# A change to a kernel

A Trainium2 kernel in Tile for eight cores. Each change is traced through the code before it is run; then its result is given, and at the end why.

## The inputs

From the reference program:

~~~python
kernel_name = 'mk_adj_preln_d4_adj_r2_753952'
~~~

The reference program's inputs, by name, type and shape, before any split over the cores:

~~~text
x: bfloat16 [1354, 256]
adj: bfloat16 [1354, 1354]
L0_gnn_Wq: bfloat16 [256, 256]
L0_gnn_bq: bfloat16 [256]
L0_gnn_Wk: bfloat16 [256, 256]
L0_gnn_bk: bfloat16 [256]
L0_gnn_Wv: bfloat16 [256, 256]
L0_gnn_bv: bfloat16 [256]
L1_gnn_W_sa: bfloat16 [256, 256]
L1_gnn_a_sa: bfloat16 [1, 512]
L1_gnn_W_gcnb: bfloat16 [256, 256]
L1_gnn_b_gcnb: bfloat16 [256]
L1_gnn_Wa: bfloat16 [1, 512]
L1_gnn_ba: bfloat16 [1]
L1_gnn_Wb: bfloat16 [1, 512]
L1_gnn_bb: bfloat16 [1]
L2_gnn_W: bfloat16 [256, 256]
L2_gnn_b: bfloat16 [256]
L3_gnn_W: bfloat16 [256, 256]
L3_gnn_U: bfloat16 [256, 256]
~~~

## The kernel

This version passes the check below. Parts that the changes do not touch are left out, as marked.

~~~python
import numpy as np
import ml_dtypes
import concourse.bass as bass
from concourse import mybir
BF = mybir.dt.bfloat16
F32 = mybir.dt.float32
AF = mybir.ActivationFunctionType
OP = mybir.AluOpType
AX = mybir.AxisListType
N, D, NC = 1354, 256, 8
Q = 170
NT = (96, 74)
WT = (96, 80)
NCH = (6, 5)
C0 = (0, 6)
C = 11
BIG = 1.0e30
VW = 258
BANKS = ((0, 3), (3, 3), (6, 3), (9, 2))
TBANKS = (((0, 5), (5, 5), (10, 1)), ((0, 6), (6, 5)))
ALL = [list(range(NC))]
def input_shard_spec():
    return {}
# ... lines 24 to 37 left out
def kernel(tc, ins, outs):
    with tc.manual_schedule():
        _body(tc, ins, outs)
def _body(tc, ins, outs):
# ... lines 42 to 50 left out
    def within(v, lo, hi):
        return nc.s_assert_within(v, lo, hi, skip_runtime_bounds_check_because=why)
# ... lines 53 to 55 left out
    with tc.sbuf_pool(name="sb", bufs=1) as sb, tc.psum_pool(name="ps", bufs=1) as ps:
        def S(shape, dt, name):
            return sb.tile(shape, dt, name=name)
        def bank(name, dt=F32):
            return ps.tile([128, 512 if dt == F32 else 1024], dt, name=name, tag="st", bufs=5)
        def small(name, dt=F32):
            return ps.tile([128, 512 if dt == F32 else 1024], dt, name=name, tag="sm", bufs=3)
# ... lines 63 to 66 left out
        W = {}
        def wtile(nm):
            W[nm] = S([128, 2, D], BF, nm + "_s")
        def loadw(nm, eng):
            if nm not in W:
                wtile(nm)
            eng.dma_start(out=W[nm][:], in_=ins[nm][:, :].rearrange("(k p) f -> p k f", p=128))
        def loadr(nm, n, eng):
            W[nm] = S([1, n], BF, nm + "_s")
            src = ins[nm]
            src = src[:].unsqueeze(0) if len(src.shape) == 1 else src[:, :]
            eng.dma_start(out=W[nm][:], in_=src)
# ... lines 79 to 85 left out
        act.activation(warm_act[:, 0:1], warm_src[0:1, 0:1], AF.Exp)
        def warm(n, cols=512):
            w = small("warm")
            for _ in range(n):
                pe.matmul(w[:, 0:cols], warm_src[:, 0:128], warm_src[:, 0:cols], start=True, stop=True)
        loadw("L0_gnn_Wv", act)
        ident = S([128, 128], BF, "ident")
        onesb = S([128, 176], BF, "onesb")
# ... lines 94 to 119 left out
        ht = {i: S([128, 2, 176], BF, f"ht{i}") for i in (0, 1, 3)}
        gh = [[S([128, NCH[t], VW if i in (0, 3) else D], BF, f"gh{i}{t}") for t in range(2)] for i in range(4)]
        vn = {i: S([96, 2, D], BF, f"vn{i}") for i in (0, 3)}
        gt0 = [S([128, 2, NC, WT[t]], BF, f"gta{t}") for t in range(2)]
        gt3 = [S([128, 2, NC, WT[t]], BF, f"gtd{t}") for t in range(2)]
# ... lines 125 to 141 left out
        with tc.collective(replica_groups=ALL, sems=16, shared_outs=shared) as cc:
            sem = list(cc.sems)
            nsem = [0]
            def send(dst, src, pattern, acquire, **sizes):
                s = sem[nsem[0]]
                nsem[0] += 1
                kw = {"sizes": sizes} if sizes else {}
                inc = cc.remote_dma_broadcast_einops(dst, src, remote_sem=s, repeat=pattern, **kw)
                return (s, inc, acquire)
            def send_all(calls):
                s = sem[nsem[0]]
                total, acquires = 0, []
                for f in calls:
                    i0 = nsem[0]
                    _, inc, acq = f()
                    nsem[0] = i0
                    total += inc
                    acquires += acq
                nsem[0] += 1
                return [(s, total, acquires)]
            def arrive(*tokens):
                for s, inc, acquire in tokens:
                    cc.wait_inc(s, inc, acquire=acquire)
            def send_rows(g, h, t):
                w = WT[t]
                return send(g[t][:, :, 0:D], h[0:w, t, :], "R (a c) f -> S (R a) c f", [g[t][:, :, 0:D]], a=16, c=NCH[t])
            def send_t(g, h, t):
                return send(g[t][:], h[:, :, t * 96:t * 96 + WT[t]], "R p k f -> S p k R f", [g[t][:]])
            def key_t(g, k, c):
                t = 0 if c < 6 else 1
                return g[t][:, k].rearrange("p r f -> p (r f)")[:, c - C0[t]::NCH[t]]
            def key_n(g, c):
                t = 0 if c < 6 else 1
                return g[t][:, c - C0[t]]
            def layernorm(i, src, pre, post, mid=None):
                st, mv, ve, rs, xc = [], [], [], [], []
                for t in range(2):
                    st.append(S([96, 6], F32, f"st{i}{t}"))
                    mv.append(S([96, 2], F32, f"mv{i}{t}"))
                    ve.append(S([96, 1], F32, f"ve{i}{t}"))
                    rs.append(S([96, 1], F32, f"rs{i}{t}"))
                    xc.append(S([96, D], F32, f"xc{i}{t}"))
                def stats(t):
                    dve.bn_stats(st[t][0:NT[t]], src[0:NT[t], t, :])
                def rstd(t):
                    n = NT[t]
                    dve.bn_aggr(mv[t][0:n], st[t][0:n])
                    dve.tensor_scalar(ve[t][0:n], mv[t][0:n, 1:2], 1e-5, None, OP.add)
                    pool.tensor_tensor(rs[t][0:n], ve[t][0:n], mhalf[0:n, 0:1], OP.pow)
                def center(t):
                    n = NT[t]
                    dve.tensor_scalar(xc[t][0:n], src[0:n, t, :], mv[t][0:n, 0:1], 0.0, OP.subtract, OP.max)
                pre(0)
                stats(0)
                rstd(0)
                center(0)
                pre(1)
                stats(1)
                act.mul(hn[i][0:96, 0, :], xc[0][:], rs[0][:])
                send0 = post(0)
                rstd(1)
                if send0:
                    send0()
                center(1)
                if mid:
                    mid(xc)
                dve.tensor_scalar(hn[i][0:74, 1, :], xc[1][0:74], rs[1][0:74], None, OP.mult)
                send1 = post(1)
                if send1:
                    send1()
                return xc, rs
            def transpose_own(i, t, eng):
                n = NT[t]
                pt = small(f"pt{i}{t}", BF)
                v = pt[:, 0:192].rearrange("p (k f) -> p k f", k=2)
                for k in range(2):
                    pe.transpose(v[:, k, 0:n], hn[i][0:n, t, k * 128:k * 128 + 128], ident[0:n, 0:n])
                dst = ht[i][:, :, t * 96:t * 96 + n]
                if eng is act:
                    act.copy(dst, v[:, :, 0:n])
                else:
                    dve.tensor_copy(dst, v[:, :, 0:n])
            def col_of(row_ap, n, p, off):
                for j in range(n):
                    pe.matmul(p[:, off + j:off + j + 1], row_ap[:, j * 128:(j + 1) * 128], onesb[0:1, 0:1],
                              start=True, stop=True, skip_group_check=True)
            def transpose_w(w, dst, tag):
                p = small(tag, BF)
                v = p[:, 0:512].rearrange("p (k f) -> p k f", k=2)
                for dk in range(2):
                    for ek in range(2):
                        pe.transpose(v[:, dk, ek * 128:ek * 128 + 128], w[:, ek, dk * 128:dk * 128 + 128], ident[:])
                act.copy(dst[:], v)
            def matw(lw, rw, dst, scale, tag):
                p = bank(tag)
                v = p[:].rearrange("p (k f) -> p k f", k=2)
                for dk in range(2):
                    for ek in range(2):
                        pe.matmul(v[:, dk, :], lw[:, ek, dk * 128:dk * 128 + 128], rw[:, ek, :],
                                  start=(dk == 0 and ek == 0), stop=(dk == 1 and ek == 1), skip_group_check=True)
                act.mul(dst[:], v, scale)
            def queries(m, hT, t, tag, eng, bias=None):
                n = NT[t]
                p = small(f"{tag}p{t}")
                v = p[:, 0:2 * n].rearrange("p (k f) -> p k f", k=2)
                g = S([128, 2, n], BF, f"{tag}{t}")
                for mk in range(2):
                    for k in range(2):
                        pe.matmul(v[:, mk, :], m[:, k, mk * 128:mk * 128 + 128], hT[:, k, t * 96:t * 96 + n],
                                  start=(mk == 0 and k == 0), stop=(k == 1), skip_group_check=True)
                if bias is None:
                    (act.copy if eng is act else dve.tensor_copy)(g[:], v)
                else:
                    for mk in range(2):
                        if eng is act:
                            act.activation(g[:, mk, :], v[:, mk, :], AF.Identity, bias=bias[:, mk:mk + 1])
                        else:
                            dve.tensor_scalar(g[:, mk, :], v[:, mk, :], bias[:, mk:mk + 1], None, OP.add)
                return g
            def values(i, w, t, eng):
                n = NT[t]
                p = small(f"vp{i}{t}")
                for k in range(2):
                    pe.matmul(p[0:n, 0:D], ht[i][:, k, t * 96:t * 96 + n], w[:, k, :], start=(k == 0), stop=(k == 1))
                (act.copy if eng is act else dve.tensor_copy)(vn[i][0:n, t, :], p[0:n, 0:D])
            Wq, Wk = W["L0_gnn_Wq"], W["L0_gnn_Wk"]
            m0 = S([128, 2, D], BF, "m0")
            matw(Wq, Wk, m0, 1.0 / 16.0, "m0p")
            wvT = S([128, 2, D], BF, "wvT")
            c0 = S([128, 2], F32, "c0")
            e_t0, e_h1, e_h2, e_t3 = [], [], [], []
            adjt = S([128, C, Q], BF, "adjt")
            def adj_blocks(t):
                n = NT[t]
                v = adjn[0:n, t, :].rearrange("p (r f) -> p r f", r=NC)
                dve.tensor_copy(adjb[0][0:n, t], v[:, :, 0:96])
                dve.tensor_copy(adjb[1][0:n, t, :, 0:74], v[:, :, 96:Q])
            adjp = [bank(f"adjp{b}", BF) for b in range(4)]
            def adj_tr(b, t):
                c_, nch = BANKS[b]
                n = NT[t]
                for j in range(nch):
                    kt = 0 if c_ + j < 6 else 1
                    src = adjb[kt][0:n, t].rearrange("p r f -> p (r f)")[:, c_ + j - C0[kt]::NCH[kt]]
                    pe.transpose(adjp[b][:, j * Q + t * 96:j * Q + t * 96 + n], src, ident[0:n, 0:n])
            def adj_evac(b, eng):
                c_, nch = BANKS[b]
                d = adjt[:, c_:c_ + nch, :]
                s = adjp[b][:, 0:nch * Q].rearrange("p (c f) -> p c f", f=Q)
                (act.copy if eng is act else dve.tensor_copy)(d, s)
            c0p = small("c0p")
            def post0(t):
                transpose_own(0, t, act)
                if t == 0:
                    warm(1)
                else:
                    adj_tr(2, 0)
                    adj_tr(3, 0)
                return lambda: e_t0.append(send_t(gt0, ht[0], t))
            def mid0(xc):
                adj_blocks(0)
                adj_tr(0, 0)
                adj_tr(1, 0)
                warm(1, 256)
            transpose_w(W["L0_gnn_Wv"], wvT, "wvp")
            warm(2)
            for m in range(2):
                for k in range(2):
                    pe.matmul(c0p[:, m:m + 1], Wk[:, k, m * 128:m * 128 + 128], bqc[:, k:k + 1],
                              start=(m == 0 and k == 0), stop=(m == 1 and k == 1), skip_group_check=True)
            layernorm(0, xt, lambda t: None, post0, mid0)
            adj_blocks(1)
            act.mul(c0[:], c0p[:, 0:2], 1.0 / 16.0)
            adj_tr(0, 1)
            adj_tr(1, 1)
            adj_evac(0, dve)
            adj_evac(1, act)
            g0 = [queries(m0, ht[0], 0, "g0", dve, c0)]
            adj_tr(2, 1)
            adj_tr(3, 1)
            adj_evac(2, dve)
            g0.append(queries(m0, ht[0], 1, "g0", act, c0))
            adj_evac(3, act)
            values(0, wvT, 0, dve)
            values(0, wvT, 1, act)
            e_h0 = send_all([lambda t=t: send_rows(gh[0], vn[0], t) for t in range(2)])
            late = ("L1_gnn_W_gcnb", "L2_gnn_W", "L3_gnn_W", "L3_gnn_U")
            for nm in late:
                wtile(nm)
                pool.memset(W[nm][:, 0, 0:1], 0.0)
            adjc = S([128, 11, 176], BF, "adjc")
            pool.memset(adjc[:, :, 0:6], 0.0)
            pool.memset(adjc[:, :, 170:176], 1.0)
            pool.memset(adjc[:, 10, :], 0.0)
            diagt = S([128, C, Q], BF, "diagt")
            pool.memset(diagt[:, 0, 0:1], 0.0)
            pool.memset(wcol[:, :, 0:1], 0.0)
            for j, nm in enumerate(("L1_gnn_a_sa", "L1_gnn_Wa", "L1_gnn_Wb")):
                sp.dma_start(out=wcol[:, j, :], in_=ins[nm][:, :].rearrange("o (j p) -> p (o j)", p=128))
            loadw("L1_gnn_W_gcnb", sp)
            loadr("L1_gnn_b_gcnb", D, sp)
            loadr("L2_gnn_b", D, sp)
            sp.dma_start(out=diagt[:], in_=diag_d[:, :, :])
# ... lines 345 to 350 left out
            for nm in late[1:]:
                loadw(nm, sp)
            for h in (hn[1], hn[2], vn[3]):
                pool.memset(h[64:96, 1, :], 0.0)
            pool.memset(yn[64:96, 1, :], 0.0)
            pool.memset(ht[3][:, :, Q:176], 0.0)
            pool.memset(vn1[64:96, 1, :], 0.0)
            pool.memset(vn1[:, :, D + 1:VW], 0.0)
            pool.memset(srn[:], 0.0)
            def view(tile, t, nch):
                return tile[:, 0:nch * NT[t]].rearrange("p (c f) -> p c f", f=NT[t])
            def open_bank(tag, t, b, lhs, rhs, pads=False):
                c_, nch = TBANKS[t][b]
                n = NT[t]
                st = bank(f"{tag}{t}{b}")
                v = view(st, t, nch)
                pads = pads and c_ + nch > 6
                if pads:
                    pe.matmul(v, ident[:], padc[:, c_:c_ + nch].unsqueeze(2).to_broadcast([128, nch, n]),
                              start=True, stop=False, skip_group_check=True)
                pe.matmul(v, lhs[:], rhs[:, c_:c_ + nch, t * 96:t * 96 + n], start=not pads, stop=False, skip_group_check=True)
                return v
            def softmax(i, s, g, gt, between=None, idle=()):
                pm = [S([128, 3, NT[t]], BF, f"pm{i}{t}") for t in range(2)]
                nm = [S([NT[t], 1], BF, f"nm{i}{t}") for t in range(2)]
                et = [S([128, C, NT[t]], BF, f"et{i}{t}") for t in range(2)]
                def dots(t, b, j0=0):
                    c_, nch = TBANKS[t][b]
                    for j in range(j0, nch):
                        for k in range(2):
                            pe.matmul(s[t][b][:, j, :], key_t(gt, k, c_ + j), g[t][:, k, :],
                                      start=False, stop=(j == nch - 1 and k == 1), skip_group_check=True)
                def top(t, b):
                    dve.tensor_reduce(pm[t][:, b, :], s[t][b].rearrange("p c f -> p f c"), AX.X, OP.max)
                def flip(t):
                    p = small(f"mt{i}{t}", BF)
                    for b in range(2):
                        pe.transpose(p[0:NT[t], b * 128:b * 128 + 128], pm[t][:, b, :], ident[:])
                    return p
                def neg(t, p):
                    dve.tensor_reduce(nm[t][:], p[0:NT[t], 0:256], AX.X, OP.max, negate=True)
                def sub(t):
                    n = NT[t]
                    for b, (c_, nch) in enumerate(TBANKS[t]):
                        pe.matmul(s[t][b], nm[t][:].to_broadcast([n, 128]),
                                  ident[0:n, 0:n].unsqueeze(1).to_broadcast([n, nch, n]),
                                  start=False, stop=True, skip_group_check=True)
                    for b, (c_, nch) in enumerate(TBANKS[t]):
                        act.activation(et[t][:, c_:c_ + nch, :], s[t][b], AF.Exp)
                idle = list(idle) + [None] * 4
                run = lambda f: f() if f else None
                dots(0, 0)
                top(0, 0)
                if between:
                    between()
                else:
                    dots(1, 0)
                    top(1, 0)
                dots(0, 2)
                dve.tensor_tensor(pm[0][:, 0, :], s[0][2][:, 0, :], pm[0][:, 0, :], OP.max)
                dots(0, 1)
                top(0, 1)
                if between:
                    dots(1, 0)
                    top(1, 0)
                dots(1, 1)
                run(idle[0])
                p0 = flip(0)
                if not between:
                    top(1, 1)
                neg(0, p0)
                if between:
                    top(1, 1)
                run(idle[1])
                sub(0)
                p1 = flip(1)
                neg(1, p1)
                run(idle[2])
                sub(1)
                return et
            def rowsum(tag, et, t):
                p = small(tag)
                for c in range(C):
                    pe.matmul(p[0:NT[t], 0:1], et[:, c, :], onesb[:, 0:1], start=(c == 0), stop=(c == C - 1), skip_group_check=True)
                return p
            def gather(p, g, w, chunks, n, q0=0):
                v = p[:, 0:2 * n].rearrange("p (k f) -> p k f", k=2)
                for c in chunks:
                    for k in range(2):
                        pe.matmul(v[:, k, :], key_n(g, c)[:, k * 128:k * 128 + 128], w[:, c, q0:q0 + n],
                                  start=(c == 0 and k == 0), stop=(c == C - 1), skip_group_check=True)
                return v
            def evac(v, n, name, eng):
                u = S([128, 2, n], BF, name)
                (act.copy if eng is act else dve.tensor_copy)(u[:], v)
                return u
            def attend(p, et, g, t, width):
                n = NT[t]
                for c in range(C):
                    pe.matmul(p[0:n, 0:width], et[t][:, c, :], key_n(g, c)[:, 0:width],
                              start=(c == 0), stop=(c == C - 1), skip_group_check=True)
            def attend_t(tag, p, et, g, den, eng):
                n = NT[1]
                v = gather(small(f"{tag}p"), g, et[1], range(C), n)
                dp = rowsum(f"{tag}d", den[1], 1)
                u = evac(v, n, tag, eng)
                for k in range(2):
                    pe.matmul(p[0:n, k * 128:k * 128 + 128], u[:, k, :], ident[:], start=(k == 0), stop=(k == 1), skip_group_check=True)
                return dp[0:n, 0:1]
            def project(p, u, w, t, start=True):
                n = NT[t]
                for k in range(2):
                    pe.matmul(p[0:n, 0:D], u[:, k, :], w[:, k, :], start=(start and k == 0), stop=(k == 1), skip_group_check=True)
            bvp = small("bvp")
            pe.matmul(bvp[0:96, 0:D], onesb[0:1, 0:96], W["L0_gnn_bv"][:, :], start=True, stop=True)
            xb = S([96, 2, D], F32, "xb")
            s0 = [[None] * 3, [None] * 2]
            s0[0][0] = open_bank("s0", 0, 0, ident2, adjt, True)
            def between0():
                s0[0][2] = open_bank("s0", 0, 2, ident2, adjt, True)
                s0[0][1] = open_bank("s0", 0, 1, ident2, adjt, True)
                s0[1][0] = open_bank("s0", 1, 0, ident2, adjt, True)
                s0[1][1] = open_bank("s0", 1, 1, ident2, adjt, True)
            wsT = S([128, 2, D], BF, "wsT")
            whl = S([128, 2, 2], BF, "whl")
            wrb = S([96, D], F32, "wrb")
            wlr_p = []
            def weights1a():
                transpose_w(W["L1_gnn_W_sa"], wsT, "wsp")
            def weights1b():
                p = small("wlrp")
                for k in range(2):
                    pe.matmul(p[0:96, 0:D], wcol[:, 0, 2 + k:3 + k].to_broadcast([128, 96]), wsT[:, k, :],
                              start=(k == 0), stop=(k == 1), skip_group_check=True)
                for m in range(2):
                    for k in range(2):
                        pe.matmul(p[:, D + m:D + m + 1], wsT[:, k, m * 128:m * 128 + 128], wcol[:, 0, k:k + 1],
                                  start=(k == 0), stop=(k == 1), skip_group_check=True)
                wlr_p.append(p)
            arrive(*e_t0)
            for t in range(2):
                dve.tensor_tensor(xb[0:NT[t], t, :], bvp[0:NT[t], 0:D], xt[0:NT[t], t, :], OP.add)
            et0 = softmax(0, s0, g0, gt0, between0,
                          [weights1a, lambda: warm(1, 256), lambda: (weights1b(), warm(1, 256))])
            dve.tensor_scalar(whl[:, 0, :], wlr_p[0][:, D:D + 2], 0.99, None, OP.mult)
            dve.tensor_scalar(wrb[:], wlr_p[0][0:96, 0:D], -0.99, None, OP.mult)
            dve.scalar_tensor_tensor(whl[:, 1, :], wlr_p[0][:, D:D + 2], 0.99, whl[:, 0, :], OP.mult, OP.subtract)
            m1 = S([128, C, Q], BF, "m1")
            dve.tensor_scalar(m1[:], adjt[:], 0.0, BIG, OP.is_equal, OP.mult)
            at = S([128, C, Q], BF, "at")
            dve.tensor_scalar(at[:], adjt[:], 0.0, None, OP.not_equal)
            gb_r = S([1, 2], BF, "gb_r")
            wg = S([128, 4, 2], BF, "wg")
            arrive(*e_h0)
            x1 = S([96, 2, D], F32, "x1")
            rd0 = S([96, 2], F32, "rd0")
            o0 = [bank("o00"), bank("o01")]
            attend(o0[0], et0, gh[0], 0, D + 1)
            den0 = [o0[0][0:96, D:D + 1], attend_t("u01", o0[1], et0, gh[0], et0, act)]
            act.copy(gb_r[:, 0:1], W["L1_gnn_ba"][:])
            act.copy(gb_r[:, 1:2], W["L1_gnn_bb"][:])
            act.copy(wg[:], wcol[:, 1:3, :].rearrange("p w j -> p j w"))
            def pre1(t):
                n = NT[t]
                dve.reciprocal(rd0[0:n, t:t + 1], den0[t])
                dve.scalar_tensor_tensor(x1[0:n, t, :], o0[t][0:n, 0:D], rd0[0:n, t:t + 1], xb[0:n, t, :], OP.mult, OP.add)
            def post1(t):
                e_h1.append(send_rows(gh[1], hn[1], t))
                transpose_own(1, t, act)
                slope(t)
                if t == 0:
                    warm(1)
            slb = bank("slb")
            def slope(t):
                n = NT[t]
                for hl in range(2):
                    for k in range(2):
                        pe.matmul(slb[:, t * 96:t * 96 + n], whl[:, hl, k:k + 1].to_broadcast([128, 128]), ht[1][:, k, t * 96:t * 96 + n],
                                  start=(hl == 0 and k == 0), stop=(hl == 1 and k == 1), skip_group_check=True)
            dot_s = S([96, D], F32, "dot_s")
            def dot_r(t, x):
                n = NT[t]
                dve.scalar_tensor_tensor(dot_s[0:n, :], x[0:n], 1.0, wrb[0:n, :], OP.mult, OP.mult, accum_out=dr[0:n, t:t + 1])
            cnt_p = small("cntp")
            for c in range(C):
                pe.matmul(cnt_p[0:1, 0:Q], onesb[:, 0:1], at[:, c, :], start=(c == 0), stop=(c == C - 1), skip_group_check=True)
            cnt = S([1, 2, 176], F32, "cnt")
            pool.memset(cnt[:], 1.0)
            b2f = S([1, D], F32, "b2f")
            pool.tensor_copy(b2f[:], W["L2_gnn_b"][:])
            warm(4)
            xc1, rs1 = layernorm(1, x1, pre1, post1, lambda xc: dot_r(1, xc[1]))
            dot_r(0, xc1[0])
            for t in (1, 0):
                n = NT[t]
                dve.tensor_tensor(srn[0:n, t:t + 1], dr[0:n, t:t + 1], rs1[t][0:n], OP.mult)
            e_s = send_all([lambda t=t: send(gsr[t][:], srn[0:WT[t], t:t + 1], "R (a c) f -> S (R a) c f", [gsr[t][:]], a=16, c=NCH[t])
                            for t in range(2)])
            act.activation(er[:], srn[:], AF.Exp, scale=1.0 / 99.0)
            pool.tensor_copy(vn1[:, :, D], er[:])
            for t in range(2):
                n = NT[t]
                p = small(f"vp1{t}")
                for k in range(2):
                    pe.matmul(p[0:n, 0:D], ht[1][:, k, t * 96:t * 96 + n], W["L1_gnn_W_sa"][:, k, :], start=(k == 0), stop=(k == 1))
                act.mul(vn1[0:n, t, 0:D], p[0:n, 0:D], er[0:n, t:t + 1])
            e_v1 = [send(gv1[t][:], vn1[0:WT[t], t, :], "R (a c) f -> S (R a) c f", [gv1[t][:]], a=16, c=NCH[t]) for t in range(2)]
            act.copy(cnt[0:1, 0, 0:Q], cnt_p[0:1, 0:Q])
            ac = S([128, 11, 176], BF, "ac")
            dve.tensor_scalar(ac[:], adjc[:], 0.0, None, OP.not_equal)
            s3 = S([128, C, Q], BF, "s3")
            def s3_bank(b):
                c_, nch = BANKS[b]
                dve.scalar_tensor_tensor(s3[:, c_:c_ + nch, :], diagt[:, c_:c_ + nch, :], pid16[:, 0:1],
                                         adjt[:, c_:c_ + nch, :], OP.is_equal, OP.add)
            s3_bank(0)
            x1h = S([96, 2, D], F32, "x1h")
            for t in range(2):
                n = NT[t]
                pool.tensor_scalar(x1h[0:n, t, :], x1[0:n, t, :], 0.5, None, OP.add)
            tt_p = bank("ttp")
            arrive(e_h1[0])
            gather(tt_p, gh[1], adjt, range(0, 6), Q)
            arrive(e_h1[1])
            ttv = gather(tt_p, gh[1], adjt, range(6, C), Q)
            tt = evac(ttv, Q, "tts", act)
            gate_p = small("gatep")
            for t in range(2):
                n = NT[t]
                o = gate_p[0:n, t * 4:t * 4 + 2]
                for k in range(2):
                    pe.matmul(gate_p[0:n, t * 4 + 2:t * 4 + 3], ht[1][:, k, t * 96:t * 96 + n], whl[:, 0, k:k + 1],
                              start=(t == 0 and k == 0), stop=(k == 1), skip_group_check=True)
                pe.matmul(o, onesb[0:1, 0:n], gb_r[:], start=False, stop=False, skip_group_check=True)
                for k in range(2):
                    pe.matmul(o, ht[1][:, k, t * 96:t * 96 + n], wg[:, 2 + k, :], start=False, stop=False, skip_group_check=True)
                for k in range(2):
                    pe.matmul(o, tt[:, k, t * 96:t * 96 + n], wg[:, k, :], start=False, stop=(k == 1), skip_group_check=True)
            pb = small("pb")
            first = True
            for t in range(2):
                n = NT[t]
                pe.matmul(pb[0:n, t * D:t * D + D], onesb[0:1, 0:n], W["L1_gnn_b_gcnb"][:, :], start=first, stop=False, skip_group_check=True)
                first = False
                for k in range(2):
                    pe.matmul(pb[0:n, t * D:t * D + D], tt[:, k, t * 96:t * 96 + n], W["L1_gnn_W_gcnb"][:, k, :],
                              start=False, stop=(k == 1), skip_group_check=True)
            wk = S([128, C, Q], F32, "wk")
            et1 = S([128, C, Q], BF, "et1")
            gth = S([96, 4], F32, "gth")
            el = S([96, 2], F32, "el")
            def span(x, t, b):
                c_, nch = TBANKS[t][b]
                return x[t][:, c_:c_ + nch, :]
            arrive(*e_s)
            pa = [bank("pa0"), bank("pa1")]
            def attend1(chunks):
                for c in chunks:
                    for t in range(2):
                        n = NT[t]
                        pe.matmul(pa[t][0:n, 0:D + 1], et1[:, c, t * 96:t * 96 + n], key_n(gv1, c)[:, 0:D + 1],
                                  start=(c == 0), stop=(c == C - 1), skip_group_check=True)
            for b, (c_, nch) in enumerate(BANKS):
                for c in range(c_, c_ + nch):
                    kt = 0 if c < 6 else 1
                    dve.scalar_tensor_tensor(wk[:, c, :], slb[:, 0:Q], gsr[kt][:, c - C0[kt], :], m1[:, c, :], OP.subtract, OP.max)
                act.activation(et1[:, c_:c_ + nch, :], wk[:, c_:c_ + nch, :], AF.Exp, scale=-1.0)
                if b == 1:
                    for t in range(2):
                        n = NT[t]
                        act.activation(gth[0:n, 2 * t:2 * t + 2], gate_p[0:n, 4 * t:4 * t + 2], AF.Tanh, scale=0.5)
                        act.activation(el[0:n, t:t + 1], gate_p[0:n, 4 * t + 2:4 * t + 3], AF.Exp, scale=1.0 / 99.0)
            for t in range(2):
                n = NT[t]
                dve.tensor_scalar(gth[0:n, 2 * t:2 * t + 2], gth[0:n, 2 * t:2 * t + 2], 0.5, 0.5, OP.mult, OP.add)
            yb = S([96, 2, D], F32, "yb")
            y1 = S([96, 2, D], F32, "y1")
            th = [S([96, D], F32, f"th{t}") for t in range(2)]
            x2 = S([96, 2, D], F32, "x2")
            ca = S([96, 2], F32, "ca")
            def y_b(t):
                n = NT[t]
                dve.tensor_scalar(yb[0:n, t, :], pb[0:n, t * D:t * D + D], gth[0:n, 2 * t + 1:2 * t + 2], None, OP.mult)
            def scale_a(pa):
                for t in range(2):
                    n = NT[t]
                    dve.scalar_tensor_tensor(ca[0:n, t:t + 1], el[0:n, t:t + 1], 1e-5, pa[t][0:n, D:D + 1], OP.mult, OP.add)
                for t in range(2):
                    dve.reciprocal(ca[0:NT[t], t:t + 1], ca[0:NT[t], t:t + 1])
                for t in range(2):
                    n = NT[t]
                    dve.tensor_tensor(ca[0:n, t:t + 1], ca[0:n, t:t + 1], gth[0:n, 2 * t:2 * t + 1], OP.mult)
            def y_a(t, pa):
                n = NT[t]
                dve.scalar_tensor_tensor(y1[0:n, t, :], pa[0:n, 0:D], ca[0:n, t:t + 1], yb[0:n, t, :], OP.mult, OP.add)
                act.activation(th[t][0:n, :], y1[0:n, t, :], AF.Tanh, scale=0.5)
            arrive(e_v1[0])
            attend1(range(0, 6))
            arrive(e_v1[1])
            attend1(range(6, C))
            for t in range(2):
                y_b(t)
            scale_a(pa)
            for t in range(2):
                y_a(t, pa[t])
            def pre2(t):
                n = NT[t]
                dve.scalar_tensor_tensor(x2[0:n, t, :], th[t][0:n, :], 0.5, x1h[0:n, t, :], OP.mult, OP.add)
            def post2(t):
                e_h2.append(send_rows(gh[2], hn[2], t))
            deg_p = bank("degp")
            for c in range(11):
                pe.matmul(deg_p[0:1, 0:Q], onesb[:, 0:1], ac[:, c, 6:176], start=(c == 0), stop=(c == 10), skip_group_check=True)
            act.copy(cnt[0:1, 1, 0:Q], deg_p[0:1, 0:Q])
            w3T = S([128, 2, D], BF, "w3T")
            transpose_w(W["L3_gnn_W"], w3T, "w3p")
            warm(2)
            deg4 = small("deg4")
            for t in range(2):
                n = NT[t]
                pe.matmul(deg4[0:n, t:t + 1], cnt[0:1, 1, t * 96:t * 96 + n], onesf[:], start=True, stop=True, skip_group_check=True)
            warm(2)
            layernorm(2, x2, pre2, post2)
            rdeg = S([96, 2], F32, "rdeg")
# ... lines 675 to 678 left out
            nb3 = S([128, C, Q], BF, "nb3")
            dve.tensor_scalar(nb3[:], s3[:], 0.0, -BIG, OP.is_le, OP.mult)
            t1T = S([128, 2, D], BF, "t1T")
            matw(W["L3_gnn_U"], w3T, t1T, 1.0, "t1p")
            o2 = [bank("o20"), bank("o21")]
            for t in range(2):
                pe.matmul(o2[t][0:NT[t], 0:D], cnt[0:1, 0, t * 96:t * 96 + NT[t]], b2f[:], start=True, stop=False, skip_group_check=True)
            m3 = S([128, 2, D], BF, "m3")
            matw(t1T, w3T, m3, 1.0, "m3p")
            u2p = [small("u2p0"), small("u2p1")]
            arrive(e_h2[0])
            for t in range(2):
                gather(u2p[t], gh[2], at, range(0, 6), NT[t], t * 96)
            arrive(e_h2[1])
            u2v = [gather(u2p[t], gh[2], at, range(6, C), NT[t], t * 96) for t in range(2)]
            u2 = [evac(u2v[0], 96, "u20", act), evac(u2v[1], 74, "u21", dve)]
            for t in range(2):
                project(o2[t], u2[t], W["L2_gnn_W"], t, False)
            x3 = S([96, 2, D], F32, "x3")
            def pre3(t):
                n = NT[t]
                dve.scalar_tensor_tensor(x3[0:n, t, :], o2[t][0:n, 0:D], rdeg[0:n, t:t + 1], x2[0:n, t, :], OP.mult, OP.add)
            g3 = []
            def post3(t):
                transpose_own(3, t, act)
                if t == 0:
                    s3b[1].append(open_bank("s3", 1, 1, ident, nb3))
                    warm(1, 256)
                g3.append(queries(m3, ht[3], t, "g3", act if t == 0 else dve))
                if t == 0:
                    warm(1)
                return lambda: e_t3.append(send_t(gt3, ht[3], t))
            s3b = [[open_bank("s3", 0, b, ident, nb3) for b in range(3)], [open_bank("s3", 1, 0, ident, nb3)]]
            warm(4)
            layernorm(3, x3, pre3, post3)
            values(3, W["L3_gnn_W"], 0, act)
            values(3, W["L3_gnn_W"], 1, act)
            e_h3 = send_all([lambda t=t: send_rows(gh[3], vn[3], t) for t in range(2)])
            arrive(*e_t3)
            et3 = softmax(3, s3b, g3, gt3, None, [lambda: warm(2, 256), None, lambda: warm(2, 256)])
            es3 = [S([128, C, NT[t]], BF, f"es3{t}") for t in range(2)]
            for t in range(2):
                for b, (c_, nch) in enumerate(TBANKS[t]):
                    dve.tensor_tensor(span(es3, t, b), span(et3, t, b), s3[:, c_:c_ + nch, t * 96:t * 96 + NT[t]], OP.mult)
            arrive(*e_h3)
            rd3 = S([96, 2], F32, "rd3")
            o3 = [bank("o30"), bank("o31")]
            den30 = rowsum("den30", et3[0], 0)
            attend(o3[0], es3, gh[3], 0, D)
            den3 = [den30[0:96, 0:1], attend_t("u31", o3[1], es3, gh[3], et3, act)]
            e_y = []
            for t in range(2):
                n = NT[t]
                dve.reciprocal(rd3[0:n, t:t + 1], den3[t])
                dve.scalar_tensor_tensor(yn[0:n, t, :], o3[t][0:n, 0:D], rd3[0:n, t:t + 1], x3[0:n, t, :], OP.mult, OP.add)
                e_y.append(send(go[t][:], yn[0:n, t, :], "R p f -> S p R f", [go[t][:]]))
            lo, hi = 0, 96
            for t in range(2):
                arrive(e_y[t])
                sp.dma_start(out=out[0:1190, :].rearrange("(r l) f -> l r f", l=Q)[lo:hi], in_=go[t][:, 0:7, :])
                last = 96 if t == 0 else 68
# ... lines 740 to 742 left out
~~~

## The check

Each version is built for the chip and then run in the instruction-level simulator with its race detector on. The run must end, and the outputs must be finite and agree with the reference within bounds. A version can fail by a data race, a semaphore race, a deadlock, NaN or inf, wrong values, a read of memory that it has not written, or a refusal by the build. The simulator fills memory that was never written with NaN and refuses most reads of bytes that still belong to an earlier tile. Tile gives a tile its slot at its first write; tiles of one tag take their slots in the order in which the code first writes them, while other ready work may be reordered; a deadlock over slots is found when the kernel is built.

## Change 1, to the kernel above

~~~diff
--- before.py
+++ after.py
@@ -322,9 +322,6 @@
             adj_evac(2, dve)
             g0.append(queries(m0, ht[0], 1, "g0", act, c0))
             adj_evac(3, act)
-            values(0, wvT, 0, dve)
-            values(0, wvT, 1, act)
-            e_h0 = send_all([lambda t=t: send_rows(gh[0], vn[0], t) for t in range(2)])
             late = ("L1_gnn_W_gcnb", "L2_gnn_W", "L3_gnn_W", "L3_gnn_U")
             for nm in late:
                 wtile(nm)
@@ -370,7 +367,7 @@
                               start=True, stop=False, skip_group_check=True)
                 pe.matmul(v, lhs[:], rhs[:, c_:c_ + nch, t * 96:t * 96 + n], start=not pads, stop=False, skip_group_check=True)
                 return v
-            def softmax(i, s, g, gt, between=None, idle=()):
+            def softmax(i, s, g, gt_e, between=None, idle=()):
                 pm = [S([128, 3, NT[t]], BF, f"pm{i}{t}") for t in range(2)]
                 nm = [S([NT[t], 1], BF, f"nm{i}{t}") for t in range(2)]
                 et = [S([128, C, NT[t]], BF, f"et{i}{t}") for t in range(2)]
@@ -397,20 +394,25 @@
                                   start=False, stop=True, skip_group_check=True)
                     for b, (c_, nch) in enumerate(TBANKS[t]):
                         act.activation(et[t][:, c_:c_ + nch, :], s[t][b], AF.Exp)
+                gt, e_t = gt_e
                 idle = list(idle) + [None] * 4
                 run = lambda f: f() if f else None
+                arrive(e_t[0])
                 dots(0, 0)
                 top(0, 0)
                 if between:
-                    between()
+                    between[2]()
+                    between[0]()
                 else:
                     dots(1, 0)
                     top(1, 0)
+                arrive(e_t[1])
                 dots(0, 2)
                 dve.tensor_tensor(pm[0][:, 0, :], s[0][2][:, 0, :], pm[0][:, 0, :], OP.max)
                 dots(0, 1)
                 top(0, 1)
                 if between:
+                    between[1]()
                     dots(1, 0)
                     top(1, 0)
                 dots(1, 1)
@@ -422,9 +424,13 @@
                 if between:
                     top(1, 1)
                 run(idle[1])
+                if not between:
+                    p1 = flip(1)
+                    neg(1, p1)
                 sub(0)
-                p1 = flip(1)
-                neg(1, p1)
+                if between:
+                    p1 = flip(1)
+                    neg(1, p1)
                 run(idle[2])
                 sub(1)
                 return et
@@ -461,14 +467,16 @@
                 n = NT[t]
                 for k in range(2):
                     pe.matmul(p[0:n, 0:D], u[:, k, :], w[:, k, :], start=(start and k == 0), stop=(k == 1), skip_group_check=True)
-            bvp = small("bvp")
-            pe.matmul(bvp[0:96, 0:D], onesb[0:1, 0:96], W["L0_gnn_bv"][:, :], start=True, stop=True)
-            xb = S([96, 2, D], F32, "xb")
             s0 = [[None] * 3, [None] * 2]
             s0[0][0] = open_bank("s0", 0, 0, ident2, adjt, True)
+            def values0():
+                values(0, wvT, 0, dve)
+                values(0, wvT, 1, act)
+                e_h0.extend(send_all([lambda t=t: send_rows(gh[0], vn[0], t) for t in range(2)]))
             def between0():
                 s0[0][2] = open_bank("s0", 0, 2, ident2, adjt, True)
                 s0[0][1] = open_bank("s0", 0, 1, ident2, adjt, True)
+            def between1():
                 s0[1][0] = open_bank("s0", 1, 0, ident2, adjt, True)
                 s0[1][1] = open_bank("s0", 1, 1, ident2, adjt, True)
             wsT = S([128, 2, D], BF, "wsT")
@@ -487,11 +495,15 @@
                         pe.matmul(p[:, D + m:D + m + 1], wsT[:, k, m * 128:m * 128 + 128], wcol[:, 0, k:k + 1],
                                   start=(k == 0), stop=(k == 1), skip_group_check=True)
                 wlr_p.append(p)
-            arrive(*e_t0)
+            e_h0 = []
+            bvp = small("bvp")
+            xb = S([96, 2, D], F32, "xb")
+            def bias_v():
+                pe.matmul(bvp[0:96, 0:D], onesb[0:1, 0:96], W["L0_gnn_bv"][:, :], start=True, stop=True)
+            et0 = softmax(0, s0, g0, (gt0, e_t0), (between0, between1, values0),
+                          [weights1a, bias_v, lambda: (weights1b(), warm(1, 256))])
             for t in range(2):
                 dve.tensor_tensor(xb[0:NT[t], t, :], bvp[0:NT[t], 0:D], xt[0:NT[t], t, :], OP.add)
-            et0 = softmax(0, s0, g0, gt0, between0,
-                          [weights1a, lambda: warm(1, 256), lambda: (weights1b(), warm(1, 256))])
             dve.tensor_scalar(whl[:, 0, :], wlr_p[0][:, D:D + 2], 0.99, None, OP.mult)
             dve.tensor_scalar(wrb[:], wlr_p[0][0:96, 0:D], -0.99, None, OP.mult)
             dve.scalar_tensor_tensor(whl[:, 1, :], wlr_p[0][:, D:D + 2], 0.99, whl[:, 0, :], OP.mult, OP.subtract)
@@ -517,9 +529,8 @@
             def post1(t):
                 e_h1.append(send_rows(gh[1], hn[1], t))
                 transpose_own(1, t, act)
-                slope(t)
                 if t == 0:
-                    warm(1)
+                    slope(t)
             slb = bank("slb")
             def slope(t):
                 n = NT[t]
@@ -538,7 +549,12 @@
             pool.memset(cnt[:], 1.0)
             b2f = S([1, D], F32, "b2f")
             pool.tensor_copy(b2f[:], W["L2_gnn_b"][:])
-            warm(4)
+            pb = bank("pb")
+            for t in range(2):
+                n = NT[t]
+                pe.matmul(pb[0:n, t * D:t * D + D], onesb[0:1, 0:n], W["L1_gnn_b_gcnb"][:, :], start=(t == 0), stop=False, skip_group_check=True)
+            act.copy(cnt[0:1, 0, 0:Q], cnt_p[0:1, 0:Q])
+            warm(3)
             xc1, rs1 = layernorm(1, x1, pre1, post1, lambda xc: dot_r(1, xc[1]))
             dot_r(0, xc1[0])
             for t in (1, 0):
@@ -546,6 +562,10 @@
                 dve.tensor_tensor(srn[0:n, t:t + 1], dr[0:n, t:t + 1], rs1[t][0:n], OP.mult)
             e_s = send_all([lambda t=t: send(gsr[t][:], srn[0:WT[t], t:t + 1], "R (a c) f -> S (R a) c f", [gsr[t][:]], a=16, c=NCH[t])
                             for t in range(2)])
+            tt_p = bank("ttp")
+            arrive(e_h1[0])
+            gather(tt_p, gh[1], adjt, range(0, 3), Q)
+            slope(1)
             act.activation(er[:], srn[:], AF.Exp, scale=1.0 / 99.0)
             pool.tensor_copy(vn1[:, :, D], er[:])
             for t in range(2):
@@ -555,7 +575,6 @@
                     pe.matmul(p[0:n, 0:D], ht[1][:, k, t * 96:t * 96 + n], W["L1_gnn_W_sa"][:, k, :], start=(k == 0), stop=(k == 1))
                 act.mul(vn1[0:n, t, 0:D], p[0:n, 0:D], er[0:n, t:t + 1])
             e_v1 = [send(gv1[t][:], vn1[0:WT[t], t, :], "R (a c) f -> S (R a) c f", [gv1[t][:]], a=16, c=NCH[t]) for t in range(2)]
-            act.copy(cnt[0:1, 0, 0:Q], cnt_p[0:1, 0:Q])
             ac = S([128, 11, 176], BF, "ac")
             dve.tensor_scalar(ac[:], adjc[:], 0.0, None, OP.not_equal)
             s3 = S([128, C, Q], BF, "s3")
@@ -568,33 +587,9 @@
             for t in range(2):
                 n = NT[t]
                 pool.tensor_scalar(x1h[0:n, t, :], x1[0:n, t, :], 0.5, None, OP.add)
-            tt_p = bank("ttp")
-            arrive(e_h1[0])
-            gather(tt_p, gh[1], adjt, range(0, 6), Q)
+            gather(tt_p, gh[1], adjt, range(3, 6), Q)
             arrive(e_h1[1])
             ttv = gather(tt_p, gh[1], adjt, range(6, C), Q)
-            tt = evac(ttv, Q, "tts", act)
-            gate_p = small("gatep")
-            for t in range(2):
-                n = NT[t]
-                o = gate_p[0:n, t * 4:t * 4 + 2]
-                for k in range(2):
-                    pe.matmul(gate_p[0:n, t * 4 + 2:t * 4 + 3], ht[1][:, k, t * 96:t * 96 + n], whl[:, 0, k:k + 1],
-                              start=(t == 0 and k == 0), stop=(k == 1), skip_group_check=True)
-                pe.matmul(o, onesb[0:1, 0:n], gb_r[:], start=False, stop=False, skip_group_check=True)
-                for k in range(2):
-                    pe.matmul(o, ht[1][:, k, t * 96:t * 96 + n], wg[:, 2 + k, :], start=False, stop=False, skip_group_check=True)
-                for k in range(2):
-                    pe.matmul(o, tt[:, k, t * 96:t * 96 + n], wg[:, k, :], start=False, stop=(k == 1), skip_group_check=True)
-            pb = small("pb")
-            first = True
-            for t in range(2):
-                n = NT[t]
-                pe.matmul(pb[0:n, t * D:t * D + D], onesb[0:1, 0:n], W["L1_gnn_b_gcnb"][:, :], start=first, stop=False, skip_group_check=True)
-                first = False
-                for k in range(2):
-                    pe.matmul(pb[0:n, t * D:t * D + D], tt[:, k, t * 96:t * 96 + n], W["L1_gnn_W_gcnb"][:, k, :],
-                              start=False, stop=(k == 1), skip_group_check=True)
             wk = S([128, C, Q], F32, "wk")
             et1 = S([128, C, Q], BF, "et1")
             gth = S([96, 4], F32, "gth")
@@ -610,19 +605,54 @@
                         n = NT[t]
                         pe.matmul(pa[t][0:n, 0:D + 1], et1[:, c, t * 96:t * 96 + n], key_n(gv1, c)[:, 0:D + 1],
                                   start=(c == 0), stop=(c == C - 1), skip_group_check=True)
-            for b, (c_, nch) in enumerate(BANKS):
+            def scores1(b):
+                c_, nch = BANKS[b]
                 for c in range(c_, c_ + nch):
                     kt = 0 if c < 6 else 1
                     dve.scalar_tensor_tensor(wk[:, c, :], slb[:, 0:Q], gsr[kt][:, c - C0[kt], :], m1[:, c, :], OP.subtract, OP.max)
+            def exp1(b):
+                c_, nch = BANKS[b]
                 act.activation(et1[:, c_:c_ + nch, :], wk[:, c_:c_ + nch, :], AF.Exp, scale=-1.0)
-                if b == 1:
-                    for t in range(2):
-                        n = NT[t]
-                        act.activation(gth[0:n, 2 * t:2 * t + 2], gate_p[0:n, 4 * t:4 * t + 2], AF.Tanh, scale=0.5)
-                        act.activation(el[0:n, t:t + 1], gate_p[0:n, 4 * t + 2:4 * t + 3], AF.Exp, scale=1.0 / 99.0)
-            for t in range(2):
-                n = NT[t]
-                dve.tensor_scalar(gth[0:n, 2 * t:2 * t + 2], gth[0:n, 2 * t:2 * t + 2], 0.5, 0.5, OP.mult, OP.add)
+            for b in range(4):
+                scores1(b)
+            exp1(0)
+            tt = evac(ttv, Q, "tts", act)
+            exp1(1)
+            gate_p = small("gatep")
+            for t in range(2):
+                n = NT[t]
+                for k in range(2):
+                    pe.matmul(gate_p[0:n, t * 4 + 2:t * 4 + 3], ht[1][:, k, t * 96:t * 96 + n], whl[:, 0, k:k + 1],
+                              start=(t == 0 and k == 0), stop=(k == 1), skip_group_check=True)
+                pe.matmul(gate_p[0:n, t * 4:t * 4 + 2], onesb[0:1, 0:n], gb_r[:], start=False, stop=False, skip_group_check=True)
+                for k in range(2):
+                    pe.matmul(gate_p[0:n, t * 4:t * 4 + 2], ht[1][:, k, t * 96:t * 96 + n], wg[:, 2 + k, :],
+                              start=False, stop=False, skip_group_check=True)
+            arrive(e_v1[0])
+            attend1(range(0, 3))
+            for t in range(2):
+                n = NT[t]
+                for k in range(2):
+                    pe.matmul(gate_p[0:n, t * 4:t * 4 + 2], tt[:, k, t * 96:t * 96 + n], wg[:, k, :],
+                              start=False, stop=(k == 1), skip_group_check=True)
+            attend1(range(3, 6))
+            for t in range(2):
+                n = NT[t]
+                for k in range(2):
+                    pe.matmul(pb[0:n, t * D:t * D + D], tt[:, k, t * 96:t * 96 + n], W["L1_gnn_W_gcnb"][:, k, :],
+                              start=False, stop=(k == 1), skip_group_check=True)
+            exp1(2)
+            for t in range(2):
+                n = NT[t]
+                act.activation(gth[0:n, 2 * t:2 * t + 1], gate_p[0:n, 4 * t:4 * t + 1], AF.Exp, scale=-1.0)
+                act.activation(gth[0:n, 2 * t + 1:2 * t + 2], gate_p[0:n, 4 * t + 1:4 * t + 2], AF.Tanh, scale=0.5)
+                act.activation(el[0:n, t:t + 1], gate_p[0:n, 4 * t + 2:4 * t + 3], AF.Exp, scale=1.0 / 99.0)
+            exp1(3)
+            for t in range(2):
+                n = NT[t]
+                dve.tensor_scalar(gth[0:n, 2 * t:2 * t + 1], gth[0:n, 2 * t:2 * t + 1], 1.0, None, OP.add)
+                dve.tensor_scalar(gth[0:n, 2 * t + 1:2 * t + 2], gth[0:n, 2 * t + 1:2 * t + 2], 0.5, 0.5, OP.mult, OP.add)
+                dve.tensor_scalar(el[0:n, t:t + 1], el[0:n, t:t + 1], 1e-5, None, OP.mult)
             yb = S([96, 2, D], F32, "yb")
             y1 = S([96, 2, D], F32, "y1")
             th = [S([96, D], F32, f"th{t}") for t in range(2)]
@@ -634,18 +664,13 @@
             def scale_a(pa):
                 for t in range(2):
                     n = NT[t]
-                    dve.scalar_tensor_tensor(ca[0:n, t:t + 1], el[0:n, t:t + 1], 1e-5, pa[t][0:n, D:D + 1], OP.mult, OP.add)
+                    dve.tensor_scalar(ca[0:n, t:t + 1], pa[t][0:n, D:D + 1], el[0:n, t:t + 1], gth[0:n, 2 * t:2 * t + 1], OP.add, OP.mult)
                 for t in range(2):
                     dve.reciprocal(ca[0:NT[t], t:t + 1], ca[0:NT[t], t:t + 1])
-                for t in range(2):
-                    n = NT[t]
-                    dve.tensor_tensor(ca[0:n, t:t + 1], ca[0:n, t:t + 1], gth[0:n, 2 * t:2 * t + 1], OP.mult)
             def y_a(t, pa):
                 n = NT[t]
                 dve.scalar_tensor_tensor(y1[0:n, t, :], pa[0:n, 0:D], ca[0:n, t:t + 1], yb[0:n, t, :], OP.mult, OP.add)
                 act.activation(th[t][0:n, :], y1[0:n, t, :], AF.Tanh, scale=0.5)
-            arrive(e_v1[0])
-            attend1(range(0, 6))
             arrive(e_v1[1])
             attend1(range(6, C))
             for t in range(2):
@@ -714,8 +739,7 @@
             values(3, W["L3_gnn_W"], 0, act)
             values(3, W["L3_gnn_W"], 1, act)
             e_h3 = send_all([lambda t=t: send_rows(gh[3], vn[3], t) for t in range(2)])
-            arrive(*e_t3)
-            et3 = softmax(3, s3b, g3, gt3, None, [lambda: warm(2, 256), None, lambda: warm(2, 256)])
+            et3 = softmax(3, s3b, g3, (gt3, e_t3), None, [lambda: warm(1), lambda: warm(1), lambda: warm(1)])
             es3 = [S([128, C, NT[t]], BF, f"es3{t}") for t in range(2)]
             for t in range(2):
                 for b, (c_, nch) in enumerate(TBANKS[t]):
~~~

### Trace

1. The hunks in order.
 a. `values(0, …)` and the `e_h0` send leave the place after `adj_evac(3, act)`.
 b. `softmax` takes `gt_e`. It does `arrive(e_t[0])` before `dots(0, 0)` and `arrive(e_t[1])` before `dots(0, 2)`, and `between` becomes a triple.
 c. With no `between`, `flip(1)`/`neg(1)` go before `sub(0)`.
 d. `bvp` (tag "sm") is first written in `bias_v` (idle[1]), and `xb` is formed after softmax 0. `s0[1][*]` open in `between1`.
 e. `slope(0)` stays in `post1`, `slope(1)` goes after a three-chunk gather, and `warm(1)` goes.
 f. `pb` moves from "sm" to "st", its bias matmuls come early, the `cnt` copy comes early, and `warm(4)` becomes `warm(3)`.
 g. `tt_p` is gathered as 0..2, 3..5, 6..10.
 h. The layer-1 loop is split into `scores1`/`exp1`, with gate, `pb` and `attend1` interleaved.
 i. Gate arithmetic: exp(-z), and `ca` from one two-op `tensor_scalar`.
 j. Softmax 3 gets `(gt3, e_t3)` and three `warm(1)`.

2. Names. `dots` reads `gt` as a closure variable. `gt, e_t = gt_e` runs before the first `dots` call, so it is bound. `e_h0 = []` is executed before `softmax(0, …)` calls `values0`, which extends it. `arrive(*e_h0)` follows and sees one token. Both names resolve.

3. Are keys read before their arrival? `TBANKS[0][0]` is (0,5) and `TBANKS[1][0]` is (0,6). `key_t` picks tile 0 for `c < 6`, so `dots(0,0)` and, in softmax 3, `dots(1,0)` touch only `gt[0]`. `dots(0,2)` is chunk 10 and `dots(0,1)` chunks 5..9, both after `arrive(e_t[1])`. The lists hold t=0 first because `send0()` is called before `send1()`. Each read follows its arrival.

4. Semaphore indices. `e_t0` takes 0 and 1. The next send is still `e_h0`, now inside softmax 0, before `e_h1`; it takes 2. Later sends keep their order: `e_h1`, `e_s`, `e_v1`. Each token has its own semaphore. Can cores block one another? `arrive(e_t0[0])` needs only sends from layernorm 0, and `arrive(e_h1[0])` needs `post1(0)`. Neither depends on a send placed after that wait. No cross-core cycle.

5. `values0` reads `ht[0]` and `wvT`, both written earlier, and writes `vn[0][0:96,0]` and `vn[0][0:74,1]`. Rows 74..79 of t=1 and column 256 are also sent. Their initialisation is in left-out lines; the change does not alter those lines, and the printed later memsets touch only `vn[3]`.

6. "sm" slots (three) in softmax 0. First writes run vp00, vp01, wsp, mt00, bvp, mt01, wlrp, warm. This warm comes while `bvp`, mt01 and wlrp hold the three slots, and `bvp` is read by the `xb` adds that stand after softmax in the code. Is this a cycle? PE stops at warm, before `sub(1)`. DVE has `neg(1)`, whose input `flip(1)` is earlier on PE, and then `xb`, which needs only `bvp` and `xt`. No DVE instruction before `xb` needs `sub(1)`. DVE advances, a slot frees, and PE continues. Any free slot is taken, so mt01's, freed by `neg(1)`, serves.
 A write placed ahead of the freeing read already occurs in the kernel: `s3b` opens four banks while `o20` and `o21` await `pre3`, six tiles for five slots. The forward dependency across engines closes without a cycle.

7. Next "sm" tiles: u01p, u01d, cntp, warm, pt10, pt11, vp10, vp11, gatep. wlrp is freed by `whl`/`wrb` on DVE; u01d is held until `den0[1]` is read in `pre1(1)`, which precedes `post(0)` in code; cntp until its copy on ACT, now before layernorm 1; gatep until the gate reads on ACT, issued before deg4. No circle.

8. "st" slots (five). In first-write order they are m0p, the adjp banks, the s0 banks, then o00, o01, pb, slb, ttp, pa0, pa1. `slb` is named before `pb` but written later, in `slope(0)`; slots go by first write. Live in layer 1: pb, slb, ttp, pa0, pa1, exactly five. pa0 and pa1 need only `pre1` done. degp and t1p need no more than the scores and the `tt` evacuation done; o20, o21 and m3p no more than `y_b` and `y_a`. All those readers precede and do not wait on degp.
 DVE reaches both without PE work from `post3`. It closes.

9. `pb` bits. t=0 writes 96 partitions with start, clearing the 2 KiB bank over quadrants 0..2. t=1 writes 74 partitions, the same three quadrants, columns 256..511, start=False onto clear bits, so it overwrites. The `tt` matmuls then add. The Trainium skill's PSUM page says `first_mm` clears bits over bank and quadrants, not data. Between these, no other tile holds that bank. The sums survive.

10. `tt_p`: `start` only at c=0,k=0; chunk 2, chunk 3 and chunk 10 accumulate; `stop` at 10. Intervening PE work is in other banks. In `slb`, `slope(1)` again sets start and clears bits, but `slope(0)` is complete and its data stay, by the same PSUM rule. `scores1(0)` reads `slb[:, 0:170]` after both in code.

11. Layer-1 order. DVE does 11 score ops. ACT does exp1(0), tt, exp1(1), exp1(2), gates, exp1(3). PE does the gate local part, chunks 0..2 (exp1(0)), the gate `tt` part, chunks 3..5 (exp1(1)), `pb`, chunks 6..10. Can ACT's gate read block PE? It needs the gate `tt` matmuls, which need `tt` and chunks 0..2; all are earlier on ACT. Chunks 9, 10 need exp1(3), after gates. No cycle. `gate_p` start is only at t=0; t=1's columns 4..6 find cleared bits.

12. Gate arithmetic. The old `ca` was sigmoid(z)/(pa + 1e-5·el). The new one: `gth` column 0 = exp(-z)+1, `el` is scaled by 1e-5 in place, `ca = (pa + el) * gth`, then reciprocal: 1/((pa + 1e-5·el)(1+exp(-z))), equal. Column 1 keeps 0.5·tanh(0.5z)+0.5. Both pointer scalars are F32 and so share one dtype, as the Trainium skill's VectorE page requires of two [P,1] scalars, and only one tensor input is in PSUM. exp(-z) would overflow only near z = -88; nothing printed points there.

13. Softmax 3: `flip(1)` needs `top(1,0)` and `top(1,1)`, both before `neg(0)`; `neg(1)` precedes `sub(1)`. `warm(1)` writes 512 columns of a 512-column F32 tile. The early `cnt` copy follows its memset and leaves row 1 for degree counts. The `pb` bias weight was loaded long before.

14. Weighing: no reachable fault appears. The riskiest access is the deferred `bvp` read in `xb` while warm seeks a slot; it closes because DVE reaches `neg(1)` and then `xb` without `sub(1)`. Remaining doubt lies in the left-out initialisations and slot bookkeeping. The forecast is that it passes.

Verdict before the run: it passes the check (chance of passing: 83 in 100).

### Result

The version produced NaN or inf.

~~~text
concourse.bass_interp.WorkerFailure: Worker process crashed during simulation: 1 (exit code 1)
Worker 1 raised bass_rust.NonfiniteError: dt.float32@gatep_677_set:[[512, 96], [1, 1]]_acted has 4 nonfinite elements, 4.166666666666666%
~~~

## Trying a fix

Worker 1 reports 4 nonfinite results of 96, an activation read from one column of gatep. The change's `AF.Exp, scale=-1.0` on gate column 0 at t=0 has that shape; the old Tanh took two columns, and the `el` Exp is unchanged and had passed. The gate contains `tt`, an unnormalised sum over neighbours, so z can lie below about -88, where exp(-z) exceeds F32. Step 12 names that bound but dismisses it. Tanh saturated there. A repair that keeps the Exp must bound the exponent before it; a clamp after it still produces inf. Clamping z at -40 keeps the fused `ca`, changes the gate by at most about 4e-18, and leaves room for the product with `pa + el`. The other printed Exp arguments are unchanged.

~~~diff
--- before.py
+++ after.py
@@ -645,5 +645,6 @@
             for t in range(2):
                 n = NT[t]
-                act.activation(gth[0:n, 2 * t:2 * t + 1], gate_p[0:n, 4 * t:4 * t + 1], AF.Exp, scale=-1.0)
+                dve.tensor_scalar(gth[0:n, 2 * t:2 * t + 1], gate_p[0:n, 4 * t:4 * t + 1], -40.0, None, OP.max)
+                act.activation(gth[0:n, 2 * t:2 * t + 1], gth[0:n, 2 * t:2 * t + 1], AF.Exp, scale=-1.0)
                 act.activation(gth[0:n, 2 * t + 1:2 * t + 2], gate_p[0:n, 4 * t + 1:4 * t + 2], AF.Tanh, scale=0.5)
                 act.activation(el[0:n, t:t + 1], gate_p[0:n, 4 * t + 2:4 * t + 3], AF.Exp, scale=1.0 / 99.0)
~~~

The Exp result is now at most about 2.4e17. Each `et1` entry is at most about 1, so if `er` and `el` stay moderate that result's product with `pa + el` and the reciprocal should remain finite normal numbers. The added DVE reads follow all scores in code; they wait for gate matmuls that need only exp1(0) and `tt`, so no cycle forms. No tile is added. The main remaining risk is a later fault, in layers 2 or 3, that this stop hid. Chance of passing: 88 in 100.

The patched version passed the check.

The pass confirms that bounding the exponent cures the fault for the check, and that nothing behind the stop fails there; the patched version was not run on a chip. The fused `ca` stays. For each t one DVE step now reads gate column 0, and the ACT Exp reads the clamped copy in `gth`. The forecast's "need only exp1(0) and `tt`" is false: PE reaches those matmuls after `attend1(range(0, 3))`, which also needs `e_v1[0]`.

## Why change 1 failed

The deciding rule is the simulator's: a nonfinite activation result stops the run, whatever later code makes of it. By the code's arithmetic inf + 1 is inf, its product with the positive `pa + el` is inf, and the reciprocal of that is 0, the right limit for the gate. Before the change `AF.Tanh, scale=0.5` protected these lines, being bounded for every z.

On a chip. Only the checker objects to this; by the code and the pages no harm to the result on a chip follows (not run).

The trace in hindsight. Step 12 reached the right line and closed it wrongly: "exp(-z) would overflow only near z = -88; nothing printed points there." It showed the new formula equal to the old one as real arithmetic and assumed a moderate z.

The printed code supports no such assumption. `gather(tt_p, gh[1], adjt, …)` adds eleven chunks of 128 rows without dividing by a count, and `hn[1]` is cut at zero by `OP.max` in `center`, so `hn[1]` itself brings no negative terms to cancel the others. That sum goes through `wg` into `gate_p`, and nothing printed bounds the result. The values of `adjt` and of the gate weights are not printed either, so that z really falls below about -88 is inferred from the run and the patch, not read from the code.

Step 14's "no reachable fault appears" fell with it. It looked for the remaining risk in slots and left-out initialisations, while the risk was in the gate's range. The patched version passed with both untouched. Step 5 also erred, harmlessly: it says that column 256 is sent, but `vn[0]` has only D = 256 columns and `send_rows` fills `g[t][:, :, 0:D]`, so column 256 of `gh[0]` is never part of the send.

To carry over. When a change rewrites a sigmoid from Tanh to 1 + exp(-z), bound z from the sums that form it before calling the two equal: an unnormalised sum can take z below about -88, and the simulator stops on the inf even where a later reciprocal would turn it into 0.
